# A change to a kernel

A Trainium2 kernel in raw Bass. Each change is traced through the code before it is run; then its result is given, and at the end why.

## The inputs

From the reference program:

~~~python
kernel_name = 'mk_xattn_seq_d1_seqx_r4_954da3'
~~~

The reference program's inputs, by name, type and shape:

~~~text
x: float32 [16, 112, 1024]
ctx_4096: float32 [16, 375, 1024]
L0_xattn_Wq: float32 [1024, 1024]
L0_xattn_Aq: float32 [1024, 16]
L0_xattn_Bq: float32 [16, 1024]
L0_xattn_Wk: float32 [1024, 256]
L0_xattn_Ak: float32 [1024, 16]
L0_xattn_Bk: float32 [16, 256]
L0_xattn_Wv: float32 [1024, 256]
L0_xattn_Av: float32 [1024, 16]
L0_xattn_Bv: float32 [16, 256]
L0_xattn_Wo: float32 [1024, 1024]
L0_xattn_Ao: float32 [1024, 16]
L0_xattn_Bo: float32 [16, 1024]
~~~

## The kernel

This version passes the check below. Parts that the changes do not touch are left out, as marked.

~~~python
from contextlib import ExitStack
import concourse.bass as bass
from concourse import mybir
ALU = mybir.AluOpType
ACT = mybir.ActivationFunctionType
AX = mybir.AxisListType
F32 = mybir.dt.float32
F32R = mybir.dt.float32r
B, NQ, H = 16, 112, 1024
NT = 375
NH, NKV, HD = 32, 8, 32
R = 16
LORA = 32.0 / 16.0
P = 128
KC = H // P
HALVES = 2
JH = NKV // HALVES
RH = NH // NKV
QH = RH * NQ
KVW = NKV * HD
TC = 3
TR = NT // TC
NTE = NT + 1
QG = 4
GROUPS = B // QG
SM = 1.0 / float(HD) ** 0.5
ROWS = B * NQ
OT = ROWS // P
BANK = 512
WBLK = H
assert TR * TC == NT and QH <= BANK and OT * P == ROWS and GROUPS * QG == B
STK = 3 * HD
NS = TC * JH
NN = JH * RH
STM = STK + 1
NAT = 0
STB = 2
TURN = 3
VA, VB = 4, 5
CTX = 6
DEN = 7
S_IN_DEN = (3, 5, 7, 9, 11)
# ... lines 43 to 48 stand in the diff
    + [("I", 0, 0.35), ("J", 0, 0.45)]
    + [("N", i, 0.03 + 0.052 * i) for i in range(JH * RH)] + [("M", 0, 0.90)]
    + [("E0", j, 0.62 + 0.08 * j) for j in range(JH)] + [("E1", j, 0.03 + 0.06 * j) for j in range(JH)],
    key=lambda item: item[2])
COST = {"S": QH, "P": 4 * QH, "D": 4 * QH, "N": NTE, "M": 2 * NQ, "V": 3 * KVW, "T": 2 * NT, "K": 3 * NTE,
        "W": 2 * BANK, "O": 6 * BANK}
LAG = 2
OLAG = 4
def half_order(h, has):
    dense = []
    if h == 0:
        for k in range(KC):
            dense += [("V", t, k) for t in range(TC) if "V" in has]
            dense += [("T", k - LAG, 0)] if "T" in has and k >= LAG else []
    if h == 1:
        for k in range(KC):
            dense += [("K", 0, k)] if "K" in has else []
            dense += [("T", KC - LAG + k // 2, 0)] if "T" in has and k % 2 == 0 and k // 2 < LAG else []
        dense += [("K", 1, k) for k in range(KC) if "K" in has]
    for name, first in (("W0", 0), ("W1", 4), ("W2", 8)):
        if name in has:
            for n in range(first, first + 4):
                dense += [("W", n, 0)] if n < KC else []
                dense += [("O", n - OLAG, 0)] if OLAG <= n < KC + OLAG else []
    need = {"S": "A", "P": "A", "D": "D", "A": "D", "I": "G", "J": "G", "N": "N", "M": "N", "E0": "K", "E1": "E1"}
    plan = [item for item in PLAN if need[item[0]] in has]
    order, at = [], 0
# ... lines 76 to 87 left out
def at_least(eng, sem, n):
    if not isinstance(n, int) or n > 0:
        eng.wait_ge(sem, n)
def xattn_kernel(nc, x, ctxt, Wq, Aq, Bq, Wk, Ak, Bk, Wv, Av, Bv, Wo, Ao, Bo, out):
    stack = ExitStack()
    with stack:
# ... lines 94 to 101 left out
        def place(name, shape, dt, at):
            n = 4
            for s in shape[1:]:
                n *= s
            return nc.alloc_sbuf_tensor_at(name, shape, dt, offset=at), at + (n + 31) // 32 * 32
        r_small = region(512 + 128 + 128 + 2 * NQ * 4 + 512)
        r_ab = region(2 * 4 * H)
        r_w = region(2 * KC * H * 4)
        r_kv = region(4 * KC * KVW * 4)
        r_ct = region(2 * KC * QG * NQ * 4)
        r_cin = region(TC * H * 4)
        r_ks = region(2 * NKV * NTE * 4)
        r_v = region(2 * TC * KVW * 4)
        r_x = region(QG * H * 4 + 2 * QG * QH * 4)
        at = r_small
        ident, at = place("ident", [P, P], F32, at)
        ones, at = place("ones", [TR, HD], F32, at)
        maxima, at = place("maxima", [NQ, HALVES, JH * RH], F32, at)
        neg_max, at = place("neg_max", [JH * RH, HALVES, NQ], F32R, at)
        a_in, at = place("a_in", [P, KC, R], F32, at)
        a_dup, at = place("a_dup", [P, KC, 4, 32], F32, r_ab)
        b_in, at = place("b_in", [P, H], F32, at)
        wq_hi, at = place("wq_hi", [P, KC, H], F32R, r_w)
        wq_lo, at = place("wq_lo", [P, KC, H], F32R, at)
        at = r_w
        qst = [None, None]
        for par in range(2):
            qst[par], at = place(f"q_stack{par}", [P, NKV, QH], F32R, at)
        probs, at = place("probs", [TR, TC, JH, QH], F32, at)
        prob_sum, at = place("prob_sum", [TR, JH, QH], F32, at)
        den_sb, at = place("denominators", [P, QH], F32, at)
        den_rows, at = place("den_rows", [NH, NQ], F32, at)
        inv_rows, at = place("inv_rows", [NH, NQ], F32, at)
# ... lines 135 to 137 left out
        assert at <= r_kv
        wk_hi, at = place("wk_hi", [P, KC, KVW], F32R, r_kv)
        wk_lo, at = place("wk_lo", [P, KC, KVW], F32R, at)
        wv_hi, at = place("wv_hi", [P, KC, KVW], F32R, at)
        wv_lo, at = place("wv_lo", [P, KC, KVW], F32R, at)
        xt_hi, at = place("xt_hi", [P, KC, QG * NQ], F32R, r_ct)
        xt_lo, at = place("xt_lo", [P, KC, QG * NQ], F32R, at)
        ct_hi, at = place("ct_hi", [P, KC, NTE], F32R, r_ct)
        ct_lo, at = place("ct_lo", [P, KC, NTE], F32R, r_ct + KC * QG * NQ * 4)
        ctx_in, at = place("ctx_in", [TR, TC, H], F32, r_cin)
        wo_hi, at = place("wo_hi", [P, KC, H], F32R, r_kv)
        wo_lo, at = place("wo_lo", [P, KC, H], F32R, r_ct)
        assert at <= r_ks
        kst, v_sb = [None, None], [None, None]
        at = r_ks
        for par in range(2):
            kst[par], at = place(f"k_stack{par}", [P, NKV, NTE], F32R, at)
        at = r_v
        for par in range(2):
            v_sb[par], at = place(f"v{par}", [TR, TC, KVW], F32, at)
        x_in, at = place("x_in", [NQ, QG, H], F32, r_x)
        qev_hi, at = place("q_out_hi", [P, QG, RH, NQ], F32R, at)
        qev_lo, at = place("q_out_lo", [P, QG, RH, NQ], F32R, at)
        def staging(tag, at):
# ... lines 162 to 167 left out
            b_st, at = place(f"b_stack{tag}", [P, H], F32R, at)
            return raw, wsum, a_st, b_st, at
        raw1, wsum1, ast1, bst1, at = staging("_qkv", r_ks)
        assert at <= r_x
# ... lines 172 to 184 stand in the diff
        den_scr = nc.dram_tensor("den_scratch", [NH, ROWS], F32, kind="Internal").ap()
        inv_scr = nc.dram_tensor("inv_scratch", [NH, ROWS], F32, kind="Internal").ap()
        def sem(name):
            return stack.enter_context(nc.semaphore(name))
# ... lines 189 to 198 left out
        b_hi = sem("b_hi")
        b_lo = sem("b_lo")
        folded = sem("folded")
# ... lines 202 to 208 stand in the diff
        q_done = sem("q_done")
        q_hi_set = sem("q_hi_set")
        q_lo_set = sem("q_lo_set")
        q_stored = sem("q_stored")
        ctx_loaded = sem("ctx_loaded")
        ct_turned = sem("ct_turned")
# ... lines 215 to 227 left out
        st_done = sem("st_done")
# ... lines 229 to 232 left out
        den_copied = sem("den_copied")
        den_stored = sem("den_stored")
        den_in = sem("den_in")
        inv_set = sem("inv_set")
        inv_stored = sem("inv_stored")
        attn_set = sem("attn_set")
# ... lines 239 to 246 left out
        o_added = sem("o_added")
# ... lines 248 to 251 left out
        def ct_bank(b, k):
            return NAT + k % 2 if isinstance(b, int) and b == 0 else TURN
        def q_bank(g, c):
            first = isinstance(g, int) and g == 0 and c in (2, 3)
            return CTX + c % 2 if first else DENSE + c % 2
        def natural(w):
            return w.rearrange("(k p) n -> k p n", p=P)
        W_ALL = [
            (Wq, Aq, Bq, H), (Wk, Ak, Bk, KVW), (Wv, Av, Bv, KVW), (Wo, Ao, Bo, H),
# ... lines 261 to 264 left out
        AB_LOADS = [16 * 5, 16 * 10, 16 * 15, 16 * (15 + NKV + 4)]
# ... lines 266 to 278 left out
        def w_block(w, n):
            if w == 0:
                return wq_hi[:, n, :], wq_lo[:, n, :]
            if w == W_O:
                return wo_hi[:, n, :], wo_lo[:, n, :]
            hi, lo = (wk_hi, wk_lo) if w == 1 else (wv_hi, wv_lo)
# ... lines 285 to 291 stand in the diff
            with eng.Fori(0, (B - 4) // 2) as pair:
                step(pair, 1, full)
                step(pair, 2, full)
            step(B // 2 - 2, 1, (full[0], full[1] - {"C"}))
            step(B // 2 - 1, 0, ({"A", "D", "V", "N", "E1"}, {"A", "D", "G", "N", "W0"}))
            step(B // 2 - 1, 1, ({"A", "D", "W1"}, {"A", "D", "G", "W2"}))
        def store_den(eng, n, b, h):
            eng.wait_ge(den_copied, n + 1)
            eng.dma_start(den_scr[h * NN:(h + 1) * NN, bass.ds(b * NQ, NQ)].rearrange("(j r) q -> j r q", j=JH),
                          den_sb[0:P:HD, :].rearrange("j (r q) -> j r q", r=RH)).then_inc(den_stored, 16)
        def load_den(eng, b):
            eng.dma_start(den_rows[:, :], den_scr[:, bass.ds(b * NQ, NQ)]).then_inc(den_in, 16)
        def store_inv(eng, b):
            eng.wait_ge(inv_set, b + 1)
            eng.dma_start(inv_scr[:, bass.ds(b * NQ, NQ)], inv_rows[:, :]).then_inc(inv_stored, 16)
        @block.sync
        def _(sp):
            def load_ab(w):
# ... lines 310 to 313 left out
                if w == W_O:
                    heads = A.rearrange("(g r d) e -> g d r e", g=NKV, r=RH)
                    for g in range(NKV):
                        half, j = g // JH, g % JH
                        sp.dma_start(a_in[j * HD:(j + 1) * HD, half * RH:(half + 1) * RH, :], heads[g]
# ... lines 319 to 323 left out
            def load_raw(w, n):
# ... lines 325 to 329 left out
                if w == W_O:
                    half, r = n // RH, n % RH
                    for j in range(JH):
                        row = ((half * JH + j) * RH + r) * HD
                        sp.dma_start(raw[g % 2][j * HD:(j + 1) * HD, :], W[row:row + HD, :]).then_inc(raw_in[g % 2], 16)
                elif w == 0:
                    sp.dma_start(raw[g % 2][:, :], W[n * P:(n + 1) * P, :]).then_inc(raw_in[g % 2], 16)
                else:
                    sp.dma_start(raw[g % 2][:, :].rearrange("p (k n) -> p k n", k=4),
# ... lines 339 to 355 stand in the diff
            for n in range(2):
                load_raw(1, n)
            def store_q(g, half):
                sp.wait_ge(q_lo_set, g * 2 * RH + (half + 1) * RH)
                for hl, t in ((0, qev_hi), (1, qev_lo)):
                    sp.dma_start(q_scr[hl, bass.ds(g * QG, QG), half, :, :].rearrange("b p n -> p b n"),
                                 t[:, :, :, :].bitcast(F32).rearrange("p b r q -> p b (r q)")
                                 ).then_inc(q_stored, 16)
            def next_x(g):
                sp.wait_ge(xt_turned, (g + 1) * KC)
                load_x(g + 1)
# ... lines 367 to 372 left out
            load_ctx(0)
# ... lines 374 to 380 left out
            def load_q(pair, off, h):
                b = 2 * pair + off
                for n, hl in enumerate((0, 1, 0)):
# ... lines 384 to 389 stand in the diff
                for h in range(HALVES):
                    load_q(0, off, h)
            def store_attn(b, h):
                sp.wait_ge(attn_set, 2 * b + h + 1)
                sp.dma_start(at_scr[:, h * RH:(h + 1) * RH, bass.ds(b * NQ, NQ)], attn[h][:, :, :]
                             ).then_inc(attn_stored[h], 16)
            def load_inv(t, par):
                heads = inv_scr.rearrange("(h j r) n -> j h r n", h=HALVES, j=JH)
                for j in range(JH):
                    for h in range(HALVES):
                        sp.dma_start(inv[par][j * HD:(j + 1) * HD, h * RH:(h + 1) * RH, :],
                                     heads[j, h, :, bass.ds(t * P, P)].partition_broadcast(HD)
                                     ).then_inc(inv_in[par], 16)
# ... lines 403 to 409 stand in the diff
                else:
                    sp.wait_ge(at_lo_set, t - 1)
                sp.dma_start(at_raw[par][:, :, :], at_scr[:, :, bass.ds(t * P, P)]).then_inc(at_in[par], 16)
                load_inv(t, par)
            def load_residual(pair, par):
                if not isinstance(pair, int) or pair > 0:
                    sp.wait_ge(out_stored[par], 16 * pair)
                sp.dma_start(res[par][:, :], x_rows[bass.ds((2 * pair + par) * P, P), :]).then_inc(res_in[par], 16)
            def store_tile(pair, par):
                t = 2 * pair + par
                sp.wait_ge(o_added, 2 * t + 2)
                sp.dma_start(out_rows[bass.ds(t * P, P), :], res[par][:, :]).then_inc(out_stored[par], 16)
# ... lines 422 to 430 stand in the diff
                        elif kind == "D":
                            store_den(sp, 2 * b + h - 1, b - 1 + h, 1 - h)
                            if "G" in has[h]:
                                load_den(sp, b - 1)
                        elif kind == "J":
                            store_inv(sp, b - 1)
                        elif kind == "K" and i == 1 and k == 0 and "C" in has[h]:
                            sp.wait_ge(ct_turned, (b + 3) * KC)
                            load_ctx(b + 3)
                        elif kind == "M":
                            sp.wait_ge(m_neg, 2 * (b + 1) + h + 1)
                            sp.dma_start(qst[(off + 1) % 2][STK:STM, h * JH:(h + 1) * JH, :].bitcast(F32)
                                         .rearrange("p j (r q) -> p (j r) q", r=RH),
                                         neg_max[:, h, :].bitcast(F32)).then_inc(m_in[h], 16)
                        elif kind == "W" and i + 1 in range(2, KC):
                            load_raw(W_O, i + 1)
                        elif kind == "E" and "Q" in has[h]:
                            sp.wait_ge(st_done, NS * (2 * b + h + 1))
                            load_q(pair, off + 2, h)
            def wo_factors():
# ... lines 451 to 459 stand in the diff
            with sp.Fori(0, OT // 2 - 2) as pair:
                for par in range(2):
                    load_attn(pair + 1, par)
                    store_tile(pair, par)
                    load_residual(pair + 1, par)
            for par in range(2):
                if par == 1:
                    sp.wait_ge(inv_stored, 16 * B)
                load_attn(OT // 2 - 1, par)
                store_tile(OT // 2 - 2, par)
                load_residual(OT // 2 - 1, par)
# ... lines 471 to 475 left out
        def _(pool):
# ... lines 477 to 495 left out
            for par, t in enumerate((ct_hi, ct_lo)):
                pool.memset(t[:, :, NT:NTE].bitcast(F32), 0.0).then_inc(ones_row, 1)
                pool.wait_ge(ones_row, par + 3)
            def step(pair, off, has):
                b = 2 * pair + off
                for h in range(HALVES):
                    n = 2 * b + h
                    for kind, i, k in half_order(h, has[h]):
                        if kind == "S" and i == 2 * JH - 1:
                            at_least(pool, den_done, n)
                            pool.wait_ge(exp_done, NS * n + 2 * JH)
                            pool.tensor_tensor(prob_sum[:, :, :], probs[:, 0, :, :], probs[:, 1, :, :], ALU.add
                                               ).then_inc(psum_added, 1)
                        elif kind == "S" and i == NS - 1:
                            pool.wait_ge(psum_added, 2 * n + 1)
                            pool.wait_ge(exp_done, NS * (n + 1))
                            pool.tensor_tensor(prob_sum[:, :, :], prob_sum[:, :, :], probs[:, 2, :, :], ALU.add
                                               ).then_inc(psum_added, 1)
                        elif kind == "W" and lo_by_pool(QKV_BLOCKS + i):
                            pool_lo(W_O, i)
            run_steps(pool, step, lambda: None)
        @block.tensor
        def _(pe):
# ... lines 519 to 523 left out
            def turn_a(w, bank):
                if w:
                    pe.wait_ge(w_summed, FIRST_BLOCK[w])
                pe.wait_ge(a_placed, w + 1)
                for k in range(KC):
                    mm = pe.transpose(ps[:, bank + k // 4, (k % 4) * P:(k % 4 + 1) * P],
                                      a_dup[:, k, :, :].rearrange("p a r -> p (a r)"), ident[:, :])
                mm.then_inc(a_turned, 1)
            def fold(w, n, bank):
                g = FIRST_BLOCK[w] + n
                width = W_ALL[w][3]
                a_st, b_st = (ast2, bst2) if w == W_O else (ast1, bst1)
                if n == 0:
                    pe.wait_ge(a_lo, w + 1)
                    pe.wait_ge(b_lo, w + 1)
                else:
                    pe.wait_ge(w_summed, g)
                for m in range(2):
                    if width == H:
                        mm = pe.matmul(ps[:, bank + m, :], a_st[:, n, :], b_st[:, m * BANK:(m + 1) * BANK],
                                       start=True, stop=True)
                    else:
                        for k in range(2):
                            mm = pe.matmul(ps[:, bank + m, k * KVW:(k + 1) * KVW], a_st[:, 4 * n + 2 * m + k, :],
# ... lines 548 to 555 stand in the diff
                                      ident[0:NQ, 0:NQ])
                mm.then_inc(xt_turned, 1)
            def q_piece(g, c, k):
# ... lines 559 to 566 stand in the diff
                        pe.wait_ge(xt_lo_set, g * KC + k + 1)
                    mm = q_piece(g, c, k)
                    if c == 2 * RH - 1:
                        if k == KC - 1:
                            mm.then_inc(q_done, 1)
                        if isinstance(g, int) and g == GROUPS - 1:
# ... lines 573 to 578 stand in the diff
                if k == 0:
                    pe.wait_ge(ctx_loaded, 16 * (b + 1))
                bank = ct_bank(b, k)
                if bank != TURN:
                    at_least(pe, ct_lo_set, k - 1)
                elif k == 0:
                    pe.wait_ge(k_lo_set, NKV * b)
                else:
                    pe.wait_ge(ct_lo_set, b * KC + k)
                for t in range(TC):
                    mm = pe.transpose(ps[:, bank, t * TR:(t + 1) * TR], ctx_in[:, t, k * P:(k + 1) * P],
                                      ident[0:TR, 0:TR])
                mm.then_inc(ct_turned, 1)
            def q_first(k):
                wait_lo(pe, k)
                pe.wait_ge(xt_lo_set, k + 1)
                for c in range(4):
                    mm = q_piece(0, c, k)
                    if k == KC - 1:
                        mm.then_inc(q_done, 1)
            turn_a(0, FOLD)
# ... lines 600 to 618 stand in the diff
                    q_chunk(g, c)
                pe.wait_ge(q_lo_set, g * 2 * RH + 2 * RH - 1)
            for c in range(2 * RH):
                q_chunk(GROUPS - 1, c)
            pe.wait_ge(q_lo_set, GROUPS * 2 * RH)
            wait_qkv(pe)
            pe.wait_ge(ones_row, 4)
            def step(pair, off, has):
                b = 2 * pair + off
                cur, nxt = off % 2, (off + 1) % 2
                for h in range(HALVES):
                    n = 2 * b + h
                    m = 2 * (b + 1) + h
                    for kind, i, k in half_order(h, has[h]):
                        if kind == "V":
                            if k == 0 and i == 0:
                                at_least(pe, k_lo_set, NKV * (b + 1) + JH)
                            dst = ps[0:TR, VA + i // 2, (i % 2) * KVW:(i % 2 + 1) * KVW]
                            rows = slice(i * TR, (i + 1) * TR)
# ... lines 638 to 641 left out
                            mm = pe.matmul(dst, ct_lo[:, k, rows], wv_hi[:, k, :], start=False,
                                           stop=(k == KC - 1), skip_group_check=True)
                            if k == KC - 1 and i >= 1:
                                mm.then_inc(v_done, 1)
                        elif kind == "T":
                            turn_ctx(b + 2, i)
                        elif kind == "K":
                            if k == 0:
                                at_least(pe, v_set, 2 * (b + 1) + 2)
# ... lines 651 to 654 left out
                            cols = slice(i * P, (i + 1) * P)
                            mm = mm3(ps[:, (VA, TURN)[i], 0:NTE], wk_hi[:, k, cols], wk_lo[:, k, cols],
                                     ct_hi[:, k, :], ct_lo[:, k, :], k == 0, k == KC - 1)
                            if k == KC - 1:
                                mm.then_inc(k_done, 1)
                        elif kind == "S":
# ... lines 661 to 667 left out
                            else:
                                pe.wait_ge(exp_done, NS * n + same[-1] + 1)
# ... lines 670 to 672 left out
                            pe.matmul(ps[0:TR, score_bank(i), 0:QH], kst[cur][0:STM, g, c * TR:(c + 1) * TR],
                                      qst[cur][0:STM, g, :], start=True, stop=True).then_inc(st_done, 1)
                        elif kind == "N":
# ... lines 676 to 681 left out
                            mm = pe.matmul(ps[0:NQ, NAT + i % 2, 0:NTE], qst[nxt][0:STK, g, rr * NQ:(rr + 1) * NQ],
                                           kst[nxt][0:STK, g, :], start=True, stop=True)
                            mm.then_inc(nat_done, 1)
# ... lines 685 to 688 left out
                        elif kind == "P":
                            pe.wait_ge(exp_done, NS * n + JH * (i + 1))
# ... lines 691 to 693 left out
                            for j in range(JH):
                                g = h * JH + j
                                mm = pe.matmul(ps[HD * j:HD * (j + 1), CTX, 0:QH],
                                               v_sb[cur][:, i, g * HD:(g + 1) * HD], probs[:, i, j, :],
                                               start=(i == 0), stop=(i == TC - 1))
                            mm.then_inc(pv_done, 1)
                        elif kind == "D":
                            denominators(n - 1)
                        elif kind == "W":
                            if i == 0:
                                pe.wait_ge(v_set, 2 * B)
                            fold(W_O, i, FOLD_O)
                        elif kind == "O":
                            if i == 0:
                                pe.wait_ge(at_lo_set, 1)
                                pe.wait_ge(m_neg, 2 * B)
                            wait_lo(pe, QKV_BLOCKS + i)
                            for m in range(2):
                                o_piece(0, m, i, NAT).then_inc(o_done, 1) if i == KC - 1 else o_piece(0, m, i, NAT)
            def o_piece(par, m, k, bank):
                cols = slice(m * BANK, (m + 1) * BANK)
                return mm3(ps[:, bank + m, :], at_hi[par][:, k, :], at_lo[par][:, k, :],
                           wo_hi[:, k, cols], wo_lo[:, k, cols], k == 0, k == KC - 1)
            def denominators(n):
                pe.wait_ge(psum_added, 2 * n + 2)
                for j in range(JH):
                    mm = pe.matmul(ps[HD * j:HD * (j + 1), DEN, 0:QH], ones[:, :], prob_sum[:, j, :],
                                   start=True, stop=True)
                mm.then_inc(den_done, 1)
            def wo_factors():
                turn_a(W_O, CTX)
            run_steps(pe, step, wo_factors)
            denominators(2 * B - 1)
            def tile(pair, par):
# ... lines 728 to 736 stand in the diff
            with pe.Fori(1, OT // 2) as pair:
                tile(pair, 0)
                tile(pair, 1)
        @block.scalar
        def _(act):
            def ab_hi(w, bank):
# ... lines 743 to 745 left out
                at_least(act, folded, FIRST_BLOCK[w])
                act.activation(b_st[:, 0:width], b_in[:, 0:width], ACT.Copy).then_inc(b_hi, 1)
                act.wait_ge(a_turned, w + 1)
                act.activation(a_st[:, :, :].rearrange("p k n -> p (k n)"),
                               ps[:, bank:bank + 2, :].rearrange("p a n -> p (a n)"), ACT.Copy, scale=LORA
                               ).then_inc(a_hi, 1)
            def block_hi(w, n):
                g = FIRST_BLOCK[w] + n
                act.wait_ge(w_summed, g + 1)
                hi, lo = w_block(w, n)
                act.activation(hi, (wsum2 if w == W_O else wsum1)[g % 2][:, :], ACT.Copy).then_inc(w_hi, 1)
            def x_hi(g, k):
                act.wait_ge(xt_turned, g * KC + k + 1)
                act.activation(xt_hi[:, k, :], ps[:, NAT + k % 2, 0:QG * NQ], ACT.Copy).then_inc(xt_hi_set, 1)
            def q_hi(g, c):
                if c % RH == 0:
                    at_least(act, q_stored, 32 * (2 * g + c // RH))
                act.wait_ge(q_done, g * 2 * RH + c + 1)
                act.activation(qev_hi[:, :, c % RH, :],
                               ps[:, q_bank(g, c), 0:QG * NQ].rearrange("p (b q) -> p b q", b=QG), ACT.Copy
                               ).then_inc(q_hi_set, 1)
            def ctx_hi(b, k):
                act.wait_ge(ct_turned, b * KC + k + 1)
                act.activation(ct_hi[:, k, 0:NT], ps[:, ct_bank(b, k), 0:NT], ACT.Copy).then_inc(ct_hi_set, 1)
            def k_hi(b, par, half, j):
                act.wait_ge(k_done, 2 * b + half + 1)
                at_least(act, st_done, NS * (2 * (b - 2) + half + 1))
                for quad in range(2):
                    op = act.activation(kst[par][HD * quad:HD * (quad + 1), half * JH + j, :],
                                        ps[HD * j:HD * (j + 1), (VA, TURN)[half], 0:NTE], ACT.Copy)
                op.then_inc(k_hi_set, 1)
            ab_hi(0, FOLD)
# ... lines 778 to 797 stand in the diff
                for k in range(KC):
                    x_hi(g + 1, k)
                q_hi(g, 2 * RH - 1)
            for c in range(2 * RH - 1):
                q_hi(GROUPS - 1, c)
            for k in range(KC):
                ctx_hi(0, k)
            q_hi(GROUPS - 1, 2 * RH - 1)
            def step(pair, off, has):
                b = 2 * pair + off
                cur, nxt = off % 2, (off + 1) % 2
                for h in range(HALVES):
                    n = 2 * b + h
                    m = 2 * (b + 1) + h
                    for kind, i, k in half_order(h, has[h]):
# ... lines 813 to 818 left out
                        elif kind == "T":
                            ctx_hi(b + 2, i)
                        elif kind == "E0":
                            k_hi(b + 2, cur, 0, i)
                        elif kind == "E1":
                            k_hi(b + 1, nxt, 1, i)
                        elif kind == "S":
                            c, j = i // JH, i % JH
                            act.wait_ge(st_done, NS * n + i + 1)
                            at_least(act, pv_done, 3 * n + c - 2)
                            at_least(act, psum_added, 2 * n - (1 if c < 2 else 0))
                            act.activation(probs[:, c, j, :], ps[0:TR, score_bank(i), 0:QH], ACT.Exp, scale=SM
                                           ).then_inc(exp_done, 1)
                        elif kind == "D":
                            copy_den(n - 1)
                        elif kind == "M":
                            act.wait_ge(m_turned, m + 1)
                            at_least(act, m_in[h], 16 * (b + 1))
                            act.activation(neg_max[:, h, :], ps[0:JH * RH, NAT, 0:NQ], ACT.Copy, scale=-1.0
# ... lines 838 to 845 stand in the diff
                act.activation(den_sb[:, :], ps[:, DEN, 0:QH], ACT.Copy).then_inc(den_copied, 1)
            def split(pair, par):
                t = 2 * pair + par
                act.wait_ge(at_normal, t + 1)
                at_least(act, o_done, 2 * (t - 1))
                act.activation(at_hi[par][:, :, :], at_raw[par][:, :, :], ACT.Copy).then_inc(at_hi_set, 1)
            def wo_factors():
                act.wait_ge(q_stored, GROUPS * HALVES * 32)
                ab_hi(W_O, CTX)
# ... lines 855 to 862 stand in the diff
                split(pair, 0)
                split(pair, 1)
        @block.vector
        def _(dve):
            dve.memset(a_dup[:, :, :, :].rearrange("p k a r -> p (k a r)"), 0.0).then_inc(a_placed_pad, 1)
            dve.wait_ge(a_placed_pad, 1)
            def ab_place(w):
                dve.wait_ge(ab_in, AB_LOADS[w])
                at_least(dve, a_turned, w)
                for quad in range(4):
                    op = dve.tensor_copy(a_dup[:, :, quad, 0:R], a_in[:, :, :])
                op.then_inc(a_placed, 1)
            def ab_lo(w, bank):
# ... lines 876 to 881 left out
                for quad in (1, 3):
                    rows = slice(32 * quad, 32 * quad + 32)
                    st = a_st[rows, :, :].rearrange("p k n -> p (k n)")
                    op = dve.scalar_tensor_tensor(out=st, in0=ps[rows, bank:bank + 2, :].rearrange("p a n -> p (a n)"),
                                                  scalar=LORA, in1=st, op0=ALU.mult, op1=ALU.subtract)
                op.then_inc(a_lo, 1)
            def block_sum(w, n, bank):
                g = FIRST_BLOCK[w] + n
                raw, wsum = (raw2, wsum2) if w == W_O else (raw1, wsum1)
                dve.wait_ge(folded, g + 1)
                dve.wait_ge(raw_in[g % 2], RAW_LOADS[g])
                if g >= 2:
                    wait_lo(dve, g - 2)
                if w == 0:
                    for m in range(2):
                        cols = slice(m * BANK, (m + 1) * BANK)
                        op = dve.tensor_tensor(
                            wsum[g % 2][:, cols].rearrange("p (r j d) -> p j r d", r=RH, j=JH),
                            ps[:, bank + m, :].rearrange("p (j r d) -> p j r d", j=JH, r=RH),
                            raw[g % 2][:, cols].rearrange("p (j r d) -> p j r d", j=JH, r=RH), ALU.add)
                else:
                    op = dve.tensor_tensor(wsum[g % 2][:, :], ps[:, bank:bank + 2, :].rearrange("p a n -> p (a n)"),
                                           raw[g % 2][:, :], ALU.add)
                op.then_inc(w_summed, 1)
            def block_lo(w, n):
                g = FIRST_BLOCK[w] + n
                if lo_by_pool(g):
                    return
                dve.wait_ge(w_hi, g + 1)
                hi, lo = w_block(w, n)
                dve.tensor_tensor(lo, (wsum2 if w == W_O else wsum1)[g % 2][:, :], hi, ALU.subtract
                                  ).then_inc(w_lo[0], 1)
            def x_lo(g, k):
                dve.wait_ge(xt_hi_set, g * KC + k + 1)
                dve.tensor_tensor(xt_lo[:, k, :], ps[:, NAT + k % 2, 0:QG * NQ], xt_hi[:, k, :], ALU.subtract
                                  ).then_inc(xt_lo_set, 1)
            def q_lo(g, c):
                dve.wait_ge(q_hi_set, g * 2 * RH + c + 1)
                dve.tensor_tensor(qev_lo[:, :, c % RH, :],
                                  ps[:, q_bank(g, c), 0:QG * NQ].rearrange("p (b q) -> p b q", b=QG),
                                  qev_hi[:, :, c % RH, :], ALU.subtract).then_inc(q_lo_set, 1)
# ... lines 923 to 926 left out
            def k_lo(b, par, half, j):
                dve.wait_ge(k_hi_set, NKV * b + half * JH + j + 1)
                dve.tensor_tensor(kst[par][2 * HD:3 * HD, half * JH + j, :],
                                  ps[HD * j:HD * (j + 1), (VA, TURN)[half], 0:NTE],
                                  kst[par][0:HD, half * JH + j, :], ALU.subtract).then_inc(k_lo_set, 1)
            ab_place(0)
            ab_lo(0, FOLD)
            for k in range(KC):
                x_lo(0, k)
                block_sum(0, k, FOLD)
                if k:
# ... lines 938 to 961 stand in the diff
                for k in range(KC):
                    x_lo(g + 1, k)
                q_lo(g, 2 * RH - 1)
            for c in range(2 * RH - 1):
                q_lo(GROUPS - 1, c)
            for k in range(KC):
                ctx_lo(0, k)
            q_lo(GROUPS - 1, 2 * RH - 1)
            ab_place(W_O)
            def invert(b):
                dve.wait_ge(den_in, 16 * (b + 1))
                at_least(dve, inv_stored, 16 * b)
                dve.reciprocal(inv_rows[:, :], den_rows[:, :]).then_inc(inv_set, 1)
            def copy_attn(b, n, h):
                dve.wait_ge(pv_done, TC * (n + 1))
                at_least(dve, attn_stored[h], 16 * b)
                dve.tensor_copy(attn[h][:, :, :].rearrange("p r q -> p (r q)"), ps[:, CTX, 0:QH]
                                ).then_inc(attn_set, 1)
            def step(pair, off, has):
                b = 2 * pair + off
                cur = off % 2
                for h in range(HALVES):
                    n = 2 * b + h
                    m = 2 * (b + 1) + h
                    for kind, i, k in half_order(h, has[h]):
                        if kind == "T":
                            ctx_lo(b + 2, i)
                        elif kind == "E0":
                            k_lo(b + 2, cur, 0, i)
                        elif kind == "E1":
                            k_lo(b + 1, (off + 1) % 2, 1, i)
                        elif kind == "N":
                            dve.wait_ge(nat_done, NN * m + i + 1)
                            dve.tensor_reduce(maxima[:, h, i:i + 1], ps[0:NQ, NAT + i % 2, 0:NT], AX.X,
                                              ALU.max).then_inc(max_done, 1)
                        elif kind == "I":
                            invert(b - 1)
                        elif kind == "A":
                            copy_attn(b - 1 + h, n - 1, 1 - h)
# ... lines 1001 to 1009 stand in the diff
                dve.tensor_tensor(at_raw[par][:, :, :], at_raw[par][:, :, :], inv[par][:, :, :], ALU.mult
                                  ).then_inc(at_normal, 1)
            def split(pair, par):
                dve.wait_ge(at_hi_set, 2 * pair + par + 1)
                dve.tensor_tensor(at_lo[par][:, :, :], at_raw[par][:, :, :], at_hi[par][:, :, :], ALU.subtract
                                  ).then_inc(at_lo_set, 1)
            def add_residual(pair, par):
                t = 2 * pair + par
                dve.wait_ge(res_in[par], 16 * (pair + 1))
# ... lines 1019 to 1032 stand in the diff
                add_residual(0, par)
                split(1, par)
            with dve.Fori(1, OT // 2 - 1) as pair:
                for par in range(2):
                    normalise(pair + 1, par)
                    add_residual(pair, par)
                    split(pair + 1, par)
# ... lines 1040 to 1043 left out
_OUTS = [((B, NQ, H), 'float32')]
# ... lines 1045 to 1061 left out
~~~

## The check

Each version is built for the chip and then run in the instruction-level simulator with its race detector on. The run must end, and the outputs must be finite and agree with the reference within bounds. A version can fail by a data race, a semaphore race, a deadlock, NaN or inf, wrong values, a read of memory that it has not written, or a refusal by the build. The simulator fills memory that was never written with NaN and refuses most reads of bytes that still belong to an earlier tile. The race detector takes semaphore waits and drains, with what follows from them, as order. Queue order serves between TensorE's matmuls and transposes, except in the row-tile case below; on another engine it does not order a compute instruction's write after an earlier compute instruction's read, whatever the distance. It also counts as data races, when nothing orders them, two engines on one PSUM bank and 32-partition quadrant, reads included; two matmuls from different row tiles of one tiling mode into one bank and quadrant; and two Pool instructions in which different Q7 cores both read or both write the same 16 partitions, the cores being counted from each operand's start partition. A wait on an engine's compute instruction covers its earlier compute instructions. Most reads of SBUF or PSUM bytes last written under another tensor's name are refused, padding included.

## Change 1, to the kernel above

~~~diff
--- before.py
+++ after.py
@@ -43,6 +43,7 @@
 FOLD = 2
 FOLD_O = 4
 DENSE = 4
+OUT = (4, 6)
 PLAN = sorted(
     [("S", i, 0.01 + 0.07 * i) for i in range(TC * JH)]
     + [("P", 0, 0.31), ("P", 1, 0.59), ("P", 2, 0.94), ("A", 0, 0.04), ("D", 0, 0.05)]
@@ -172,13 +173,19 @@
         raw2, wsum2, ast2, bst2, at = staging("_o", r_x)
         assert at <= top[0]
         at_raw, at_hi, at_lo, inv, res = ([None, None] for _ in range(5))
-        for par in range(2):
-            at = r_w + par * NKV * QH * 4
-            at_raw[par], at = place(f"attn_rows{par}", [P, KC, P], F32, at)
-            at_hi[par], at = place(f"attn_hi{par}", [P, KC, P], F32R, at)
-            at_lo[par], at = place(f"attn_lo{par}", [P, KC, P], F32R, at)
-            res[par], at = place(f"residual{par}", [P, H], F32, r_ks + par * NKV * NTE * 4)
-            inv[par], at = place(f"inv_tile{par}", [P, KC, P], F32, at)
+        at_raw[0], at = place("attn_rows0", [P, KC, P], F32, r_ab)
+        inv[0], at = place("inv_tile0", [P, KC, P], F32, at)
+        assert at <= r_w
+        at_hi[0], at = place("attn_hi0", [P, KC, P], F32R, max(r_cin, r_ct + KC * H * 4))
+        at_lo[0], at = place("attn_lo0", [P, KC, P], F32R, at)
+        assert at <= r_ks
+        at_raw[1], at = place("attn_rows1", [P, KC, P], F32, r_w)
+        at_hi[1], at = place("attn_hi1", [P, KC, P], F32R, at)
+        at_lo[1], at = place("attn_lo1", [P, KC, P], F32R, at)
+        assert at <= r_w + NKV * QH * 4
+        inv[1], at = place("inv_tile1", [P, KC, P], F32, r_ks)
+        res[1], at = place("residual1", [P, H], F32, at)
+        res[0], at = place("residual0", [P, H], F32, r_ks + NKV * NTE * 4)
         ps = stack.enter_context(nc.psum_tensor("ps", [P, 8, BANK], F32))
         q_scr = nc.dram_tensor("q_scratch", [2, B, HALVES, P, QH], F32, kind="Internal").ap()
         at_scr = nc.dram_tensor("attn_scratch", [P, KC, ROWS], F32, kind="Internal").ap()
@@ -202,7 +209,7 @@
         w_summed = sem("w_summed")
         w_hi = sem("w_hi")
         w_lo = [sem("w_lo_dve"), sem("w_lo_pool")]
-        x_loaded = sem("x_loaded")
+        x_loaded = [sem("x_loaded0"), sem("x_loaded1")]
         xt_turned = sem("xt_turned")
         xt_hi_set = sem("xt_hi_set")
         xt_lo_set = sem("xt_lo_set")
@@ -285,7 +292,7 @@
             return (t[:, 4 * n:4 * n + 4, :].rearrange("p k n -> p (k n)") for t in (hi, lo))
         def run_steps(eng, step, wo_factors):
             full = ({"A", "D", "V", "T", "N", "Q", "E1"}, {"A", "D", "G", "T", "K", "C", "N", "Q"})
-            step(-1, 0, (set(), {"K", "C"}))
+            step(-1, 0, (set(), {"K"}))
             step(-1, 1, ({"V", "T", "N", "E1"}, {"T", "K", "C", "N"}))
             wo_factors()
             step(0, 0, (full[0] - {"D"}, full[1] - {"G"}))
@@ -339,17 +346,22 @@
                                  W[n * 4 * P:(n + 1) * 4 * P, :].rearrange("(k p) n -> p k n", p=P)
                                  ).then_inc(raw_in[g % 2], 16)
             def load_x(g):
-                sp.dma_start(x_in[:, :, :], x[bass.ds(g * QG, QG), :, :].rearrange("b q n -> q b n")
-                             ).then_inc(x_loaded, 16)
+                for half in range(2):
+                    load_x_half(g, half)
+            def load_x_half(g, half):
+                cols = slice(half * H // 2, (half + 1) * H // 2)
+                sp.dma_start(x_in[:, :, cols], x[bass.ds(g * QG, QG), :, cols].rearrange("b q n -> q b n")
+                             ).then_inc(x_loaded[half], 16)
             def load_ctx(b):
                 sp.dma_start(ctx_in[:, :, :],
                              ctxt[bass.ds(b, 1), :, :].rearrange("b (t p) n -> p (b t) n", p=TR)
                              ).then_inc(ctx_loaded, 16)
             sp.wait_ge(zeroed, 1)
             load_ab(0)
+            load_x_half(0, 0)
             load_raw(0, 0)
             load_raw(0, 1)
-            load_x(0)
+            load_x_half(0, 1)
             for n in range(2, KC):
                 load_raw(0, n)
             load_ab(1)
@@ -384,6 +396,8 @@
                     sp.dma_start(qst[off % 2][32 * n:32 * n + HD, h * JH:(h + 1) * JH, :].bitcast(F32),
                                  q_scr[hl, bass.ds(b, 1), h, :, :].rearrange("b (j d) n -> d (b j) n", d=HD)
                                  ).then_inc(q_in[h][off % 2], 16)
+            sp.wait_ge(ct_turned, KC)
+            load_ctx(1)
             sp.wait_ge(q_stored, GROUPS * HALVES * 32)
             sp.wait_ge(q_done, GROUPS * 2 * RH)
             for off in range(2):
@@ -403,7 +417,6 @@
             def load_attn(pair, par):
                 t = 2 * pair + par
                 if isinstance(pair, int) and pair == 0:
-                    sp.wait_ge(st_done, 2 * NS * (B - 1 + par))
                     for h in range(HALVES):
                         sp.wait_ge(attn_stored[h], 16 * 3)
                     sp.wait_ge(inv_stored, 16 * 3)
@@ -422,9 +435,12 @@
             def step(pair, off, has):
                 b = 2 * pair + off
                 for h in range(HALVES):
+                    if "W0" in has[h]:
+                        load_attn(0, 0)
                     if "W1" in has[h]:
-                        load_attn(0, 0)
-                        load_residual(0, 0)
+                        sp.wait_ge(st_done, NS * 2 * (B - 1))
+                        load_attn(0, 1)
+                        load_residual(0, 1)
                     for kind, i, k in half_order(h, has[h]):
                         if kind == "A":
                             store_attn(b - 1 + h, 1 - h)
@@ -451,9 +467,9 @@
                 load_raw(W_O, 0)
                 load_raw(W_O, 1)
             run_steps(sp, step, wo_factors)
-            load_attn(0, 1)
-            load_residual(0, 1)
             store_attn(B - 1, 1)
+            sp.wait_ge(st_done, NS * 2 * B)
+            load_residual(0, 0)
             for h in range(HALVES):
                 sp.wait_ge(attn_stored[h], 16 * B)
             sp.wait_ge(inv_stored, 16 * (B - 1))
@@ -548,8 +564,8 @@
                                            b_st[:, 0:KVW], start=True, stop=True)
                 mm.then_inc(folded, 1)
             def turn_x(g, k):
-                if k == 0:
-                    pe.wait_ge(x_loaded, 16 * g + 16)
+                if k in (0, KC // 2):
+                    pe.wait_ge(x_loaded[k // (KC // 2)], 16 * g + 16)
                 at_least(pe, xt_lo_set, g * KC + k - 1)
                 for b in range(QG):
                     mm = pe.transpose(ps[:, NAT + k % 2, b * NQ:(b + 1) * NQ], x_in[:, b, k * P:(k + 1) * P],
@@ -559,8 +575,10 @@
                 cols = slice(c * P, (c + 1) * P)
                 return mm3(ps[:, q_bank(g, c), 0:QG * NQ], wq_hi[:, k, cols], wq_lo[:, k, cols],
                            xt_hi[:, k, :], xt_lo[:, k, :], k == 0, k == KC - 1)
-            def q_chunk(g, c):
-                if c >= 1:
+            def q_chunk(g, c, after={}):
+                if isinstance(g, int) and g == 0 and c in (4, 5):
+                    pe.wait_ge(q_lo_set, c - 3)
+                elif c >= 1:
                     pe.wait_ge(q_lo_set, g * 2 * RH + c - 1)
                 for k in range(KC):
                     if c == 0:
@@ -573,6 +591,8 @@
                             turn_ctx(0, k)
                         else:
                             turn_x(g + 1, k)
+                    if k in after:
+                        after[k]()
                 if c < 2 * RH - 1:
                     mm.then_inc(q_done, 1)
             def turn_ctx(b, k):
@@ -600,19 +620,16 @@
             for k in range(KC):
                 turn_x(0, k)
                 fold(0, k, FOLD)
-                if k:
-                    q_first(k - 1)
+                if k >= 2:
+                    q_first(k - 2)
+            q_first(KC - 2)
             q_first(KC - 1)
             turn_a(1, FOLD)
             q_chunk(0, 4)
             fold(1, 0, FOLD)
-            q_chunk(0, 5)
-            fold(1, 1, FOLD)
-            turn_a(2, FOLD)
-            q_chunk(0, 6)
-            fold(2, 0, FOLD)
-            q_chunk(0, 7)
-            fold(2, 1, FOLD)
+            q_chunk(0, 5, {4: lambda: fold(1, 1, FOLD)})
+            q_chunk(0, 6, {1: lambda: turn_a(2, FOLD)})
+            q_chunk(0, 7, {0: lambda: fold(2, 0, FOLD), 5: lambda: fold(2, 1, FOLD)})
             pe.wait_ge(q_lo_set, 2 * RH - 1)
             with pe.Fori(1, GROUPS - 1) as g:
                 for c in range(2 * RH):
@@ -728,9 +745,13 @@
                 t = 2 * pair + par
                 pe.wait_ge(at_lo_set, t + 1)
                 for m in range(2):
-                    at_least(pe, o_added, 2 * t + m - 1)
+                    if isinstance(pair, int) and pair == 0:
+                        pe.wait_ge(attn_set, 2 * B)
+                        pe.wait_ge(den_copied, 2 * B)
+                    else:
+                        pe.wait_ge(o_added, 2 * t + m - 3)
                     for k in range(KC):
-                        mm = o_piece(par, m, k, DENSE)
+                        mm = o_piece(par, m, k, OUT[par])
                     mm.then_inc(o_done, 1)
             wait_lo(pe, FIRST_BLOCK[4] - 1)
             tile(0, 1)
@@ -778,20 +799,21 @@
             for k in range(KC):
                 x_hi(0, k)
                 block_hi(0, k)
+            q_hi(0, 0)
+            q_hi(0, 1)
             ab_hi(1, FOLD)
-            for c in range(4):
+            for c in range(2, 5):
                 q_hi(0, c)
-            q_hi(0, 4)
             block_hi(1, 0)
+            block_hi(1, 1)
             q_hi(0, 5)
-            block_hi(1, 1)
             ab_hi(2, FOLD)
             q_hi(0, 6)
-            block_hi(2, 0)
             for k in range(KC):
                 x_hi(1, k)
+                if k in (0, 5):
+                    block_hi(2, k // 5)
             q_hi(0, 7)
-            block_hi(2, 1)
             with act.Fori(1, GROUPS - 1) as g:
                 for c in range(2 * RH - 1):
                     q_hi(g, c)
@@ -838,8 +860,10 @@
                                            ).then_inc(m_neg, 1)
                         elif kind == "W":
                             block_hi(W_O, i)
-                        elif kind == "O" and i == 0:
-                            split(0, 0)
+                            if i == 2:
+                                split(0, 0)
+                        elif kind == "O" and i == 2:
+                            split(0, 1)
             def copy_den(n):
                 act.wait_ge(den_done, n + 1)
                 at_least(act, den_stored, 16 * n)
@@ -855,8 +879,8 @@
             run_steps(act, step, wo_factors)
             copy_den(2 * B - 1)
             store_den(act, 2 * B - 1, B - 1, 1)
-            split(0, 1)
             act.wait_ge(den_stored, 16 * 2 * B)
+            act.wait_ge(inv_set, B - 1)
             load_den(act, B - 1)
             store_inv(act, B - 1)
             with act.Fori(1, OT // 2) as pair:
@@ -938,24 +962,24 @@
                     block_lo(0, k - 1)
             block_lo(0, KC - 1)
             ab_place(1)
+            q_lo(0, 0)
+            q_lo(0, 1)
             ab_lo(1, FOLD)
-            for c in range(5):
+            for c in range(2, 5):
                 q_lo(0, c)
-            block_sum(1, 0, FOLD)
-            block_lo(1, 0)
+            for n in range(2):
+                block_sum(1, n, FOLD)
+                block_lo(1, n)
+            ab_place(2)
             q_lo(0, 5)
-            block_sum(1, 1, FOLD)
-            block_lo(1, 1)
-            ab_place(2)
             ab_lo(2, FOLD)
             q_lo(0, 6)
-            block_sum(2, 0, FOLD)
-            block_lo(2, 0)
             for k in range(KC):
                 x_lo(1, k)
+                if k in (0, 5):
+                    block_sum(2, k // 5, FOLD)
+                    block_lo(2, k // 5)
             q_lo(0, 7)
-            block_sum(2, 1, FOLD)
-            block_lo(2, 1)
             with dve.Fori(1, GROUPS - 1) as g:
                 for c in range(2 * RH - 1):
                     q_lo(g, c)
@@ -1001,9 +1025,12 @@
                         elif kind == "W":
                             block_sum(W_O, i, FOLD_O)
                             block_lo(W_O, i)
-                        elif kind == "O" and i == 0:
-                            normalise(0, 0)
-                            split(0, 0)
+                            if i == 2:
+                                normalise(0, 0)
+                                split(0, 0)
+                        elif kind == "O" and i == 2:
+                            normalise(0, 1)
+                            split(0, 1)
             def normalise(pair, par):
                 dve.wait_ge(at_in[par], 16 * (pair + 1))
                 dve.wait_ge(inv_in[par], 16 * NKV * (pair + 1))
@@ -1019,14 +1046,12 @@
                 for m in range(2):
                     dve.wait_ge(o_done, 2 * t + m + 1)
                     part = res[par][:, m * BANK:(m + 1) * BANK]
-                    bank = NAT if isinstance(pair, int) and t == 0 else DENSE
+                    bank = NAT if isinstance(pair, int) and t == 0 else OUT[par]
                     dve.tensor_tensor(part, ps[:, bank + m, :], part, ALU.add).then_inc(o_added, 1)
             def wo_factors():
                 ab_lo(W_O, CTX)
             run_steps(dve, step, wo_factors)
             copy_attn(B - 1, 2 * B - 1, 1)
-            normalise(0, 1)
-            split(0, 1)
             invert(B - 1)
             for par in range(2):
                 normalise(1, par)
~~~

### Trace

1. Hunks in order.
- `OUT = (4, 6)`: PSUM banks for output tiles.
- Placement: `at_raw[0]`, `inv[0]` go to `r_ab`; `at_hi[0]`, `at_lo[0]` to `r_cin`; the par 1 set to `r_w`; `inv[1]`, `res[1]` to `r_ks`; `res[0]` to the second K stack.
- `x_loaded` becomes two semaphores.
- "C" leaves `step(-1, 0)`; `load_ctx(1)` is issued directly after `ct_turned` KC.
- `load_x` is split by column halves.
- `load_attn(0, *)` and `load_residual(0, *)` move; the `st_done` wait moves to the callers.
- `turn_x` waits per half; `q_chunk` gets `after` and waits `c - 3` for chunks 4 and 5.
- The PE, ACT and DVE prologues are reordered.
- `tile` writes `OUT[par]` behind new waits.
- `split` and `normalise` of tiles 0 and 1 move to W 2 and O 2.
- ACT gains `act.wait_ge(inv_set, B - 1)`.
- `add_residual` reads `OUT[par]`.

2. Sizes. `[P, KC, P]` F32 is 8*128*4 = 4096 B. `r_ab` has 8192 B: `a_dup` 4096, then `b_in` 4096, so `at_raw[0]` and `inv[0]` end exactly at `r_w` if regions touch. `r_ct` is 2*8*448*4 = 28672 B, `r_cin` 12288 B. `r_ct + KC*H*4` is `r_ct`+32768, and two tiles end at `r_ct`+40960, which is 28672+12288, hence `r_ks`. `region` itself is left out; any gap between regions only adds room. The `r_w` trio is 12288 of 14336 B. `inv[1]` plus `res[1]` is 8192 of a K stack of 8*376*4 = 12032 B. All asserts hold.

3. x halves. Half 0 is columns 0 to 511, so k = 0..3; half 1 is k = 4..7. `turn_x` waits `x_loaded[0]` at k = 0 and `x_loaded[1]` at k = 4, each for 16g+16. `load_x(g + 1)` follows `xt_turned` (g+1)*KC, so neither half is overwritten early and each semaphore has one DMA in flight. That closes.

4. Context 1. Does SP block on `ct_turned` KC while PE needs SP? `turn_ctx(0, k)` sits in chunk 7 of the last group and needs `ctx_loaded` 16, from `load_ctx(0)`, issued earlier. The line after the new load waits for all of `q_stored`, so every Q store stands before it on this queue. `load_ctx(2)` still comes from b = -1 with `ct_turned` 2*KC. The count 16*(b+1) is intact.

5. PE prologue. k = 0, 1: turn and fold only; k = 2: `q_first(0)`; k = 7: `q_first(5)`; then 6 and 7. `fold(0, k)` needs `w_summed` k, and DVE's `block_sum` needs `folded` and older lows; neither needs `q_first`. `q_done` reaches 4. Chunk 4 writes bank 4 after `q_lo_set` 1 (chunk 0, bank 4); chunk 5 writes bank 5 after 2 (chunk 1). Chunks 2 and 3 are in banks 6 and 7. Chunk 6 waits 5, whose fifth low is chunk 4; chunk 7 waits 6. `q_lo` itself waits on `q_hi_set`, so both readers are finished.

6. Can the three reordered prologues lock? DVE runs q_lo 0, 1, then `ab_lo(1)`; ACT runs q_hi 0, 1, then `ab_hi(1)`; PE has issued `turn_a(1)` right after `q_first`. Next q 2..4: `q_hi(0, 4)` needs `q_stored` 32, hence q_lo 0..3, already ahead. `block_sum(1, 0)` needs `folded` 9, issued after chunk 4. `block_sum(1, 1)` needs `folded` 10, inside chunk 5 after k = 4; that fold needs `w_summed` 9, available. `ab_place(2)` precedes `q_lo(0, 5)`, and `turn_a(2)` in chunk 6 needs `a_placed` 3 and `w_summed` 10: met without chunk 6. `ab_hi(2)` needs `folded` 10 and `a_turned` 3. Good.
Chunk 7: turn k = 0, `fold(2, 0)` (`a_lo` 3 is set before q_lo 6), turns 1..5, `fold(2, 1)` needing `w_summed` 11. DVE does x_lo(1,0), block_sum(2,0), block_lo (ACT: x_hi(1,0), block_hi(2,0)), x_lo 1..5, block_sum(2,1). Turn k = 5 waits `xt_lo_set` 12, satisfied by x_lo(1,3), which no fold blocks. No cycle in the printed lines.
SP's lines around `next_x` are left out. Chunk 7 already needed x group 1, and no printed SP wait there asks for block 10 or 11, so the later sums block nothing visible.
`mm` in `q_chunk` stays the q piece's handle, since `after[k]()` does not rebind it. The folds use banks 2 and 3, so the chunk's open group in bank 4 or 5 keeps its bits; the Trainium skill's PSUM page confines a clear to the bank and quadrants written.

7. Does the early `load_attn(0, 0)`, at b = 14, h = 1, hit live data? It writes over `a_dup` and `b_in`. The last reader of `a_dup` is `turn_a(W_O, CTX)`; of `b_in`, `ab_hi` and `ab_lo` for W_O, all in `wo_factors` before step b = 0. SP waits `attn_stored[h]` 48, which follows `attn_set`, which follows `copy_attn` on DVE after `ab_lo`, then `pv_done` on PE after `turn_a`, then `exp_done` on ACT after `ab_hi`. A wait on an engine's compute instruction covers its earlier compute instructions, so all are ordered. Tile 0 needs rows 0..127, batches 0 and 1; 48 covers batches 0..2, tile 1 as well.

8. `at_hi[0]` lies on `ctx_in`. The last context read is `turn_ctx(15)`, at step b = 13; ACT's `ctx_hi(15)` waited for it, and DVE's `at_lo[0]` write comes after `at_hi_set`. The last load, `load_ctx(15)`, was waited on by PE. `wo_lo` ends at `r_ct`+32768, where `at_hi[0]` starts. Both tiles are written whole under their own names before O 0, which waits `at_lo_set` 1.

9. Tile 1: `st_done` NS*2*15 = 360 covers every score matmul through b = 14. `qst[0]` and K stack 0 serve even batches; N at b = 14 reads stack 1, and E1 there writes stack 1. `res[0]` on stack 1 waits `st_done` 384, all scores.
Deadlock? ACT's `split(0, 0)` at W 2 waits on DVE, DVE on SP's DMA, issued at the head of that half. At O 2 the same holds, with SP waiting only for b = 14 scores, which PE issued earlier. ACT and DVE keep the same order, so neither waits on a later item of the other.

10. Output banks. `tile(0, 1)` writes banks 6 and 7 (CTX, DEN) after `attn_set` 32 and `den_copied` 32: the last readers of both. For t = 2, banks 4, 5 wait `o_added` 1 and 2, and `wait_lo` has covered the W_O sums there. For t = 3, m = 0 waits 3, the first addition of tile 1, which freed bank 6; t = 13, m = 1 waits 24, the second addition of tile 11. `add_residual` reads NAT for t = 0, otherwise `OUT[par]`: same banks.

11. Reuse. `load_attn(1, 0)` waits `at_lo_set` 1, after `normalise(0, 0)` read `inv[0]` and both splits read `at_raw[0]`. `split` for t = 2 waits `o_done` 2, tile 0 done. With `split(0, 1)` gone from ACT's tail, `load_den(B - 1)` needs `invert(14)` to have read `den_rows`; `inv_set` 15 says so, and DVE issues that inversion in step 15, ahead of anything waiting on ACT's tail. `invert(15)` waits `inv_stored` 240, from SP's J. SP then proceeds to `load_attn(1, 0)`. No cycle.

12. Weighing: no fault was found. The riskiest access is `at_raw[0]` and `inv[0]` over `a_dup` and `b_in`, closed by `sp.wait_ge(attn_stored[h], 16 * 3)`; next is `tile(0, 1)` in banks 6 and 7, closed by `pe.wait_ge(den_copied, 2 * B)`. The residual risk is the unprinted SP order in the prologue. The forecast is a pass.

Verdict before the run: it passes the check (chance of passing: 82 in 100).

### Result

The version passed the check.

## Why change 1 passed

A near version failed with a data race:

~~~text
RaceCondition: Single-core race (core 0)
WRITE(den_rows_63) without proper synchronization with prior op READ(den_rows_63) which is DVE instruction #951, but this WRITE is only synchronized with DVE instructions through #950. The current op is SDMA packets on HWDGE queue of Activation (qActDynamicHW) engines 0,1,2,3,4,5,6,7,8,9,10,11,12,13,14,15 (#1 on engine 0).
Prior Instruction I-7002 : DVE Reciprocal wait:S[inv_stored]>=224 out=[dt.float32@inv_rows_64_set:[[112, 32], [1, 112]]] in=[dt.float32@den_rows_63_set:[[112, 32], [1, 112]]]  update:S[inv_set]++1
[cut]
~~~

From that version to this one:

~~~diff
--- before.py
+++ after.py
@@ -881,4 +881,5 @@
             store_den(act, 2 * B - 1, B - 1, 1)
             act.wait_ge(den_stored, 16 * 2 * B)
+            act.wait_ge(inv_set, B - 1)
             load_den(act, B - 1)
             store_inv(act, B - 1)
~~~

The order most easily lost is the one between `invert(14)` reading `den_rows` and ACT's `load_den(act, B - 1)` overwriting it. Before the change, ACT's tail ran `split(0, 1)`, which waits `at_normal` 2. DVE raised that in a `normalise(0, 1)` placed after all its steps, so it covered `invert(14)`.

The change moves both to "O" 2, which the "W1" half issues: batch 15, h = 0. `invert(14)` is an "I" item of the next half, so `at_normal` 2 no longer covers it. `den_stored` 512 shows only that the denominators reached DRAM.

`act.wait_ge(inv_set, B - 1)` waits for 15; `invert(0)` to `invert(14)` make exactly 15 increments.

The near version lacks only that line. Its message names a Reciprocal waiting `inv_stored` >= 224 = 16 * 14, that is `invert(14)`, as DVE #951. The write to `den_rows` goes out on the Activation queue and is ordered only through #950.

The deciding rule comes from the check and the message: a write after another engine's read needs a semaphore wait that covers the read. Other risks close too: `attn_stored` 48 for the tiles over `a_dup` and `b_in`, `st_done` 360 and 384 for those over the stacks, `attn_set` 32 for bank 6 and `den_copied` 32 for bank 7. How the race would end on a chip is not run.

The trace in hindsight. Step 11 decided it: it saw `split(0, 1)` leave ACT's tail and counted `inv_set` 15 as covering `invert(14)`, the pair the near version's message names.

Step 6 has one loose claim: x_lo(1,3), "which no fold blocks". `block_sum(2, 0)` stands before it on DVE and needs `folded` 11 from `fold(2, 0)`; PE issues that fold after k = 0, ahead of the turn at k = 5, so the conclusion stands.

Step 12 is loose too: it has `pe.wait_ge(den_copied, 2 * B)` close banks 6 and 7, but `copy_den` reads only bank 7 (`DEN`). Bank 6 (`CTX`) is read by `copy_attn` on DVE and is closed by `attn_set` 32, as step 10 had said. The other counts recompute. Step 2 rested on the left-out `region` and step 6 on SP lines near `next_x`; the pass settles both for the simulator.

To carry over. When a block with a cross-engine wait is moved earlier, list the reads that wait used to cover and check that each later overwrite, a DMA's included, still has a wait whose count reaches the last of them.
